# A change to a kernel

A Trainium2 kernel in Tile for eight cores. Each change is traced through the code before it is run; then its result is given, and at the end why.

## The inputs

The reference program's inputs, by name, type and shape, before any split over the cores:

~~~text
x: bfloat16 [8, 512, 32, 32]
L0_conv_Wq: bfloat16 [512, 512]
L0_conv_bq: bfloat16 [512]
L0_conv_Wk: bfloat16 [512, 512]
L0_conv_bk: bfloat16 [512]
L0_conv_Wv: bfloat16 [512, 512]
L0_conv_bv: bfloat16 [512]
L0_conv_Wp: bfloat16 [512, 512]
L0_conv_bp: bfloat16 [512]
L1_conv_g_w: bfloat16 [256, 512]
L1_conv_g_b: bfloat16 [256]
L1_conv_theta_w: bfloat16 [256, 512]
L1_conv_theta_b: bfloat16 [256]
L1_conv_phi_w: bfloat16 [256, 512]
L1_conv_phi_b: bfloat16 [256]
L1_conv_W_w: bfloat16 [512, 256]
L1_conv_W_b: bfloat16 [512]
L1_conv_gamma: bfloat16 [512]
L1_conv_beta: bfloat16 [512]
~~~

## The kernel

This version passes the check below.

~~~python
from contextlib import ExitStack
import concourse.bass as bass
import concourse.tile as tile
from concourse import mybir
from concourse.libnrt import (
    PhysicalAddress,
    get_dma_mask_from_physical,
    logical_to_physical_core_id,
)
from concourse.masks import make_identity
BF = mybir.dt.bfloat16
F32 = mybir.dt.float32
ALU = mybir.AluOpType
ACTF = mybir.ActivationFunctionType
AX = mybir.AxisListType
PE = mybir.EngineType.PE
DVE = mybir.EngineType.DVE
ACT = mybir.EngineType.Activation
POOL = mybir.EngineType.Pool
P = 128
NB = 8
C = 512
N = 1024
HALF = 512
EPS = 1e-5
RZ_LO = 1e-20
RZ_HI = 1e20
M_ALL = NB * N
WARM = 8
def input_shard_spec():
    return {"x": (("core_a", "core_b", "hbm"), None, None, None)}
def kernel(tc, ins, outs):
    nc = tc.nc
    with ExitStack() as ctx:
        _emit(ctx, tc, nc, ins, outs[0])
def _emit(ctx, tc, nc, ins, out):
    cp = ctx.enter_context(tc.tile_pool(name="consts", bufs=1))
    wk = ctx.enter_context(tc.tile_pool(name="work", bufs=2))
    psM = ctx.enter_context(tc.tile_pool(name="psM", bufs=2, space=bass.MemoryType.PSUM))
    psS_ctx = tc.tile_pool(name="psS", bufs=3, space=bass.MemoryType.PSUM)
    psS = psS_ctx.__enter__()
    late_pool = []
    xin = ins["x"][:].rearrange("b (k p) h w -> p (b k) (h w)", p=P)
    x = cp.tile([P, 4, N], BF, name="x")
    wkT = cp.tile([P, 4, C], BF, name="wkT")
    wqT = cp.tile([P, 4, C], BF, name="wqT")
    wvT = cp.tile([P, 4, C], BF, name="wvT")
    wpT = cp.tile([P, 4, C], BF, name="wpT")
    tpwT = cp.tile([P, 4, C], BF, name="tpwT")
    wwT = cp.tile([P, 2, C], BF, name="wwT")
    gwN = cp.tile([P, 2, C], BF, name="gwN")
    def wload(dst, src, lo, hi, base=0):
        nc.sync.dma_start_transpose(out=dst[:, :, base + lo:base + hi], in_=src[lo:hi, :])
    def col(name, key, k, eng):
        t = cp.tile([P, k], BF, name=name + "_b")
        eng.dma_start(out=t[:], in_=ins[key][:].rearrange("(k p) -> p k", p=P))
        return t
    warm = cp.tile([P, HALF], BF, name="warm")
    nc.vector.memset(warm[:], 0.0)
    wload(wkT, ins["L0_conv_Wk"], 0, 128)
    def xload(eng, k, hh):
        eng.dma_start(out=x[:, k:k + 2, hh * HALF:(hh + 1) * HALF], in_=xin[:, k:k + 2, hh * HALF:(hh + 1) * HALF])
    for k, hh in ((0, 0), (2, 0), (0, 1)):
        xload(nc.scalar, k, hh)
    wload(wqT, ins["L0_conv_Wq"], 0, 128)
    xload(nc.sync, 2, 1)
    bv = cp.tile([P, C], BF, name="bv")
    nc.scalar.dma_start(out=bv[:], in_=ins["L0_conv_bv"][:].unsqueeze(0).broadcast_to([P, C]))
    wload(wvT, ins["L0_conv_Wv"], 0, 256)
    wload(wkT, ins["L0_conv_Wk"], 128, 256)
    wload(wqT, ins["L0_conv_Wq"], 128, 256)
    wload(wkT, ins["L0_conv_Wk"], 256, 512)
    wload(wqT, ins["L0_conv_Wq"], 256, 512)
    wload(wvT, ins["L0_conv_Wv"], 256, 512)
    wload(wpT, ins["L0_conv_Wp"], 0, 512)
    wload(tpwT, ins["L1_conv_theta_w"], 0, 256)
    wload(tpwT, ins["L1_conv_phi_w"], 0, 256, base=256)
    wload(wwT, ins["L1_conv_W_w"], 0, 512)
    nc.sync.dma_start(out=gwN[:], in_=ins["L1_conv_g_w"][:].rearrange("(k p) c -> p k c", p=P))
    ident = cp.tile([P, P], BF, name="ident")
    make_identity(nc, ident[:])
    bk_b = col("bk", "L0_conv_bk", 4, nc.gpsimd)
    bq_b = col("bq", "L0_conv_bq", 4, nc.gpsimd)
    ones = cp.tile([P, P], BF, name="ones")
    nc.gpsimd.memset(ones[:], 1.0)
    mhalf = cp.tile([P, 1], F32, name="mhalf")
    nc.gpsimd.memset(mhalf[:], -0.5)
    late = [("bp", "L0_conv_bp", 4), ("gb", "L1_conv_g_b", 2), ("wb", "L1_conv_W_b", 4),
            ("gamma", "L1_conv_gamma", 4), ("beta", "L1_conv_beta", 4)]
    late_b = [col(n, k, w, nc.sync) for n, k, w in late]
    tpb = cp.tile([P, C], BF, name="tpb")
    nc.sync.dma_start(out=tpb[:, 0:256], in_=ins["L1_conv_theta_b"][:].unsqueeze(0).broadcast_to([P, 256]))
    nc.sync.dma_start(out=tpb[:, 256:512], in_=ins["L1_conv_phi_b"][:].unsqueeze(0).broadcast_to([P, 256]))
    def cast(name, t):
        f = cp.tile([P, t.shape[1]], F32, name=name)
        nc.vector.tensor_copy(f[:], t[:])
        return f
    K = [cp.tile([P, N], BF, name=f"K{p}") for p in range(4)]
    V = cp.tile([P, 8, 8, 66], BF, name="V")
    nc.gpsimd.memset(V[:, :, :, 64:65], 1.0)
    oT = cp.tile([P, 4, 8, P], BF, name="oT")
    O = [cp.tile([P, 4, HALF], BF, name=f"O{h}") for h in range(2)]
    x1 = [cp.tile([P, 4, HALF], BF, name=f"x1_{h}") for h in range(2)]
    tp = [cp.tile([P, C], BF, name=f"tp{i}") for i in range(8)]
    rz = cp.tile([P, 8, 8], F32, name="rz")
    z = [cp.tile([P, N], BF, name=f"z{j}") for j in range(4)]
    st = [cp.tile([P, 18 if j == 0 else 4], F32, name=f"st{j}") for j in range(4)]
    zall = [cp.tile([P, 7, N], BF, name=f"zall{j}") for j in range(4)]
    stall = [cp.tile([P, 8, 18 if j == 0 else 4], F32, name=f"stall{j}") for j in range(4)]
    Q = {}
    E = {}
    AVs = {}
    def mtile():
        return psM.tile([P, 512], F32, name="pm", tag="pm")
    def bank():
        return psS.tile([P, 2, 512], F32, name="s", tag="s")
    turn, wide = [0], [True]
    def tbank(seq=None):
        if not late_pool:
            return mtile()
        turn[0] += 1
        seq = seq or ("zt,pm,zt,zt,t,zt,pm,zt" if wide[0] else "t,pm,pm").split(",")
        tag = seq[turn[0] % len(seq)]
        if tag == "pm":
            return mtile()
        return late_pool[0].tile([P, 512], F32, name=tag, tag=tag, bufs=5 if tag == "zt" else 1)
    def acc(pm, ops, lo=0, hi=None):
        n = len(ops)
        for k in range(lo, n if hi is None else hi):
            nc.tensor.matmul(pm, lhsT=ops[k][0], rhs=ops[k][1], start=k == 0, stop=k == n - 1)
    def kops(p, h):
        return [(wkT[:, k, p * P:(p + 1) * P], x[:, k, h * HALF:(h + 1) * HALF]) for k in range(4)]
    def e_K(pm, p, h):
        nc.vector.tensor_scalar(out=K[p][:, h * HALF:(h + 1) * HALF], in0=pm,
                                scalar1=bk[:, p:p + 1], scalar2=None, op0=ALU.add)
    def u_K(p, h):
        pm = mtile()
        acc(pm[:], kops(p, h))
        e_K(pm[:], p, h)
    def qops(p, h):
        return [(wqT[:, k, p * P:(p + 1) * P], x[:, k, h * HALF:(h + 1) * HALF]) for k in range(4)]
    def e_Q(pm, p, h):
        Q[(p, h)] = q = wk.tile([P, HALF], BF, name="Q", tag="Q", bufs=3)
        nc.vector.tensor_scalar(out=q[:], in0=pm, scalar1=bq[:, p:p + 1], scalar2=None, op0=ALU.add)
    def u_Q(p, h):
        pm = mtile()
        acc(pm[:], qops(p, h))
        e_Q(pm[:], p, h)
    def vstep(pm, mb, c):
        acc(pm, [(x[:, k, mb * P:(mb + 1) * P], wvT[:, k, c * 256:(c + 1) * 256]) for k in range(4)])
    def e_V(pm, mb, c):
        nc.vector.tensor_tensor(
            out=V[:, mb:mb + 2, 4 * c:4 * c + 4, 0:64], in0=pm.rearrange("p (m h d) -> p m h d", m=2, d=64),
            in1=bv[:, c * 256:(c + 1) * 256].rearrange("p (h d) -> p h d", d=64).unsqueeze(1).broadcast_to([P, 2, 4, 64]),
            op=ALU.add)
    def new_E(p, h):
        E[(p, h)] = wk.tile([P, 8, 2, HALF], BF, name="E", tag="E", bufs=2)
    def qk(p, h, m):
        if m == 0:
            new_E(p, h)
        s = bank()
        q = Q[(p, h)]
        for j in range(2):
            nc.tensor.matmul(s[:, j, :], lhsT=K[p][64 * j:64 * j + 64, m * P:(m + 1) * P],
                             rhs=q[64 * j:64 * j + 64, :], start=True, stop=True)
        return s
    def ex(s, p, h, m):
        nc.scalar.activation(out=E[(p, h)][:, m, :, :], in_=s[:], func=ACTF.Exp, scale=0.125)
    def avv(pm):
        return pm[:, 0:260].rearrange("p (b d) -> p b d", d=65)
    def m_AV(pm, p, h, j, nbs):
        e = E[(p, h)]
        for nb in nbs:
            acc(avv(pm)[:, nb, :], [(e[:, m, j, nb * P:(nb + 1) * P], V[:, m, 2 * p + j, 0:65]) for m in range(8)])
    def e_AV(pm, p, h, j):
        hd = 2 * p + j
        r = rz[:, hd, 4 * h:4 * h + 4]
        nc.vector.reciprocal(out=r, in_=avv(pm)[:, :, 64])
        nc.vector.tensor_tensor(out=oT[:, p, 4 * h:4 * h + 4, j * 64:j * 64 + 64], in0=avv(pm)[:, :, 0:64],
                                in1=r.unsqueeze(2).broadcast_to([P, 4, 64]), op=ALU.mult)
    def u_AV(p, h, j):
        pm = tbank()
        m_AV(pm, p, h, j, range(4))
        e_AV(pm, p, h, j)
    def u_D(p, h):
        nc.sync.dma_start_transpose(out=O[h][:, p, :].rearrange("c (b n) -> c b n", n=P),
                                    in_=oT[:, p, 4 * h:4 * h + 4, :].rearrange("n b c -> n (b c)"))
    def u_T(p, h):
        pm = tbank().bitcast(BF)
        for nb in range(4):
            nc.tensor.transpose(pm[:, nb * P:(nb + 1) * P], oT[:, p, 4 * h + nb, :], ident[:])
        nc.vector.tensor_copy(O[h][:, p, :], pm[:, 0:512])
    def pops(oc, h):
        return [(wpT[:, k, oc * P:(oc + 1) * P], O[h][:, k, :]) for k in range(4)]
    def e_P(pm, oc, h):
        nc.vector.scalar_tensor_tensor(out=x1[h][:, oc, :], in0=pm, scalar=bp[:, oc:oc + 1],
                                       in1=x[:, oc, h * HALF:(h + 1) * HALF], op0=ALU.add, op1=ALU.add)
    def u_P(oc, h):
        pm = tbank()
        acc(pm[:], pops(oc, h))
        e_P(pm[:], oc, h)
    def tops(i):
        h, nb = divmod(i, 4)
        return [(x1[h][:, k, nb * P:(nb + 1) * P], tpwT[:, k, :]) for k in range(4)]
    def e_TP(pm, i):
        nc.vector.tensor_tensor(out=tp[i][:], in0=pm, in1=tpb[:], op=ALU.add)
    def u_TP(i):
        pm = tbank()
        acc(pm[:], tops(i))
        e_TP(pm[:], i)
    f = cp.tile([P, 2, 256], BF, name="f")
    okt = cp.tile([P, 64], F32, name="okt")
    cnt = cp.tile([P, 1], F32, name="cnt")
    badp = cp.tile([P, 1], BF, name="badp")
    badc = cp.tile([P, 1], F32, name="badc")
    badall = cp.tile([P, NB], F32, name="badall")
    flag = cp.tile([P, 1], mybir.dt.int32, name="flag")
    a2 = cp.tile([P, 2, C], BF, name="a2")
    A = [cp.tile([P, 4, P], BF, name=f"A{j}") for j in range(4)]
    epsv = cp.tile([P, 18], F32, name="epsv")
    nc.gpsimd.memset(epsv[:], 0.0)
    nc.gpsimd.memset(epsv[:, 2:3], M_ALL * EPS)
    after = cp.tile([P, 1], BF, name="after")
    after2 = cp.tile([P, 1], BF, name="after2")
    zc = cp.tile([P, N], BF, name="zc")
    wbz = cp.tile([P, 4], F32, name="wbz")
    def fops(cc):
        return [(tp[i][:, cc * P:(cc + 1) * P], tp[i][:, 256:512]) for i in range(8)]
    def e_f(pm, cc):
        if cc == 0:
            nc.vector.tensor_scalar(out=f[:, cc, :], in0=pm, scalar1=1.0 / N, scalar2=None, op0=ALU.mult)
        else:
            nc.scalar.activation(out=f[:, cc, :], in_=pm, func=ACTF.Copy, scale=1.0 / N)
    def aops(dc, lo, hi):
        return [(f[:, cc, dc * P:(dc + 1) * P], wwT[:, cc, lo:hi]) for cc in range(2)]
    def e_a2(pm, dc, lo, hi):
        if dc == 0:
            nc.vector.tensor_copy(a2[:, dc, lo:hi], pm)
        else:
            nc.scalar.copy(out=a2[:, dc, lo:hi], in_=pm)
    def slow_attention():
        for h in range(2):
            for p in range(4):
                if h == 0:
                    u_K(p, 0)
                    u_K(p, 1)
                u_Q(p, h)
                new_E(p, h)
                q, e = Q[(p, h)], E[(p, h)]
                nc.vector.tensor_scalar(out=q[:], in0=q[:], scalar1=0.125, scalar2=None, op0=ALU.mult)
                for j in range(2):
                    lo, hi = 64 * j, 64 * j + 64
                    for nb in range(4):
                        s = [tbank() for _ in range(2)]
                        nm = wk.tile([P, 2], F32, name="nm", tag="nm")
                        for c in range(2):
                            nc.tensor.matmul(s[c][:], lhsT=q[lo:hi, nb * P:(nb + 1) * P],
                                             rhs=K[p][lo:hi, c * HALF:(c + 1) * HALF], start=True, stop=True)
                            nc.vector.tensor_reduce(out=nm[:, c:c + 1], in_=s[c][:], axis=AX.X, op=ALU.max, negate=True)
                        nc.vector.tensor_tensor(out=nm[:, 0:1], in0=nm[:, 0:1], in1=nm[:, 1:2], op=ALU.min)
                        en = z[nb]
                        for c in range(2):
                            nc.scalar.activation(out=en[:, c * HALF:(c + 1) * HALF], in_=s[c][:], func=ACTF.Exp,
                                                 bias=nm[:, 0:1])
                        pt = tbank().bitcast(BF)
                        for m in range(8):
                            nc.tensor.transpose(pt[:, m * P:(m + 1) * P], en[:, m * P:(m + 1) * P], ident[:])
                        nc.scalar.copy(out=e[:, :, j, nb * P:(nb + 1) * P],
                                       in_=pt[:, 0:1024].rearrange("p (m n) -> p m n", n=P))
                u_AV(p, h, 0)
                u_AV(p, h, 1)
                u_T(p, h)
    def part(opsf, ids, hi):
        pms = []
        for i in ids:
            o = opsf(i)
            pm = tbank()[:, 0:o[0][1].shape[-1]]
            acc(pm, o, 0, hi)
            pms.append(pm)
        return pms
    def rest(opsf, evac, ids, pms, lo):
        for pm, i in zip(pms, ids):
            acc(pm, opsf(i), lo)
            evac(pm, i)
    zpm = {}
    def flag_check():
        rzf = rz[:].rearrange("p a b -> p (a b)")
        nc.vector.tensor_scalar(out=okt[:], in0=rzf, scalar1=RZ_LO, scalar2=None, op0=ALU.is_ge)
        nc.vector.scalar_tensor_tensor(out=okt[:], in0=rzf, scalar=RZ_HI, in1=okt[:], op0=ALU.is_le, op1=ALU.mult,
                                       accum_out=cnt[:])
        nc.vector.tensor_scalar(out=badp[:], in0=cnt[:], scalar1=64.0, scalar2=None, op0=ALU.is_lt)
    def flag_sum():
        pm = tbank()
        nc.tensor.matmul(pm[:, 0:1], lhsT=ones[:], rhs=badp[:], start=True, stop=True)
        nc.vector.tensor_copy(badc[:], pm[:, 0:1])
    def tail(first):
        p1, eP1 = (lambda oc: pops(oc, 1)), (lambda pm, oc: e_P(pm, oc, 1))
        if first:
            pa = part(p1, (0, 1), 3)
            u_T(3, 1)
            flag_check()
            pa += part(p1, (2, 3), 3)
            rest(p1, eP1, range(4), pa, 3)
        else:
            for oc in range(4):
                for h in range(2):
                    u_P(oc, h)
            for i in range(4):
                u_TP(i)
        pa = part(tops, (4, 5), 3)
        rest(tops, e_TP, (4, 5), pa, 3)
        u_TP(6)
        u_TP(7)
        if first:
            flag_sum()
        for cc in range(2):
            pm = part(fops, (cc,), 8)[0]
            e_f(pm, cc)
        wide[0] = False
        ident_z(0)
        a2_part(0, P)
        ident_z(1)
        A_part(0)
        a2_part(P, 2 * P)
        z_part(0)
        A_part(1)
        a2_part(2 * P, C)
        z_part(1)
        A_part(2)
        ident_z(2)
        A_part(3)
        ident_z(3)
        z_part(2)
        z_part(3)
        wide[0] = True
    def z_cols(j):
        return ((0, 0, HALF), (1, 0, 256), (1, 256, HALF)) if j == 0 else ((0, 0, HALF), (1, 0, HALF))
    def ident_z(j):
        zpm[j] = [tbank(["zt"]) for _ in z_cols(j)]
        for t, (h, lo, hi) in zip(zpm[j], z_cols(j)):
            nc.tensor.matmul(t[:, 0:hi - lo], lhsT=ident[:], rhs=x1[h][:, j, lo:hi], start=True, stop=False)
    def a2_part(lo, hi):
        for dc in range(2):
            pm = tbank()[:, 0:hi - lo]
            acc(pm, aops(dc, lo, hi))
            e_a2(pm, dc, lo, hi)
    def A_part(j):
        js = slice(j * P, (j + 1) * P)
        for i in range(2):
            pm = tbank()
            for k in range(2):
                acc(pm[:, k * P:(k + 1) * P],
                    [(gwN[:, dc, (2 * i + k) * P:(2 * i + k + 1) * P], a2[:, dc, js]) for dc in range(2)])
            src = pm[:, 0:2 * P].rearrange("p (k c) -> p k c", k=2)
            if i == 0 and j < 2:
                nc.vector.tensor_copy(A[j][:, 0:2, :], src)
                if j == 1:
                    nc.vector.tensor_tensor(out=stall[0][:, 7], in0=st[0][:], in1=epsv[:], op=ALU.add)
                    nc.vector.tensor_copy(after[:], A[1][:, 1, P - 1:P])
                continue
            if i == 1:
                acc(pm[:, 2 * P:2 * P + 1], [(a2[:, dc, js], late_b[1][:, dc:dc + 1]) for dc in range(2)])
            nc.scalar.copy(out=A[j][:, 2 * i:2 * i + 2, :], in_=src)
            if i == 1:
                if j == 1:
                    nc.scalar.copy(out=after2[:], in_=A[1][:, 3, P - 1:P])
                nc.scalar.activation(out=wbz[:, j:j + 1], in_=pm[:, 2 * P:2 * P + 1], func=ACTF.Identity,
                                     bias=wb[:, j:j + 1])
    def z_part(j):
        bias = wbz[:, j:j + 1]
        for q, (t, (h, lo, hi)) in enumerate(zip(zpm[j], z_cols(j))):
            pm = t[:, 0:hi - lo]
            for k in range(4):
                nc.tensor.matmul(pm, lhsT=A[j][:, k, :], rhs=x1[h][:, k, lo:hi], start=False, stop=k == 3)
            zs = z[j][:, h * HALF + lo:h * HALF + hi]
            if j == 0:
                nc.vector.bn_stats(out=st[0][:, 6 * q:6 * q + 6], in_=pm)
                nc.scalar.activation(out=zs, in_=pm, func=ACTF.Identity, bias=bias)
                continue
            sq = wk.tile([P, HALF], BF, name="sq", tag="sq")
            nc.scalar.activation(out=zs, in_=pm, func=ACTF.Identity, bias=bias, accum_out=st[j][:, h:h + 1])
            nc.scalar.activation(out=sq[:], in_=pm, func=ACTF.Square, bias=bias, accum_out=st[j][:, 2 + h:3 + h])
            if h == 1:
                nc.scalar.copy(out=stall[j][:, 7], in_=st[j][:])
        if j == 0:
            means = st[0][:].rearrange("p (g s) -> p g s", s=3)[:, :, 1]
            nc.vector.tensor_scalar(out=means, in0=means, scalar1=bias, scalar2=None, op0=ALU.add)
    def split(ops, evac, cost):
        box = []
        def one():
            box.append(mtile())
            acc(box[0][:, 0:ops()[0][1].shape[-1]], ops(), 0, 2)
        def two():
            o = ops()
            pm = box[0][:, 0:o[0][1].shape[-1]]
            acc(pm, o, 2)
            evac(pm)
        return [(cost / 2, one), (cost / 2, two)]
    def av1(p, h, j, last):
        box = []
        def one():
            box.append(mtile())
            m_AV(box[0], p, h, j, (0, 1))
        def two():
            m_AV(box[0], p, h, j, (2, 3))
            e_AV(box[0], p, h, j)
            if last:
                u_D(p, h)
        return [(0.58, one), (0.58, two)]
    def av_(p, h):
        return av1(p, h, 0, False) + av1(p, h, 1, True)
    def Us(ops, evac):
        return split(ops, evac, 1.05)
    def UK_(p, h):
        return Us(lambda: kops(p, h), lambda pm: e_K(pm, p, h))
    def UQ_(p, h):
        return Us(lambda: qops(p, h), lambda pm: e_Q(pm, p, h))
    def UP(oc, h):
        return Us(lambda: pops(oc, h), lambda pm: e_P(pm, oc, h))
    def UTP(i):
        return Us(lambda: tops(i), lambda pm: e_TP(pm, i))
    def UV(mb, c):
        box = []
        def one():
            box.append(mtile())
            vstep(box[0][:, 0:256], mb, c)
        def two():
            vstep(box[0][:, 256:512], mb + 1, c)
            e_V(box[0][:], mb, c)
        return [(0.53, one), (0.53, two)]
    VA = [UV(mb, 0) for mb in (0, 2, 4, 6)]
    VB = [UV(mb, 1) for mb in (0, 2, 4, 6)]
    memo = {}
    def once(fn):
        def get(*a):
            if (fn, a) not in memo:
                memo[(fn, a)] = fn(*a)
            return memo[(fn, a)]
        return get
    av, UK, UQ = once(av_), once(UK_), once(UQ_)
    fill = {
        0: UK(1, 0) + UK(1, 1) + UQ(1, 0) + VA[0] + VA[1] + VA[2] + VA[3],
        1: UK(2, 0) + UK(2, 1) + UQ(2, 0) + VB[0] + av(0, 0),
        2: UK(3, 0) + UK(3, 1) + UQ(3, 0) + VB[1] + VB[2] + av(1, 0),
        3: VB[3] + UQ(0, 1) + av(2, 0),
        4: UQ(1, 1) + av(3, 0) + UQ(2, 1),
        5: UQ(3, 1) + av(0, 1) + UP(0, 0) + UP(1, 0),
        6: UP(2, 0) + UP(3, 0) + av(1, 1) + UTP(0) + UTP(1),
        7: UTP(2) + av(2, 1),
    }
    units = []
    for kk in range(8):
        total = sum(c for c, _ in fill[kk])
        at = 0.0
        for c, u in fill[kk]:
            at += c
            units.append((8 * kk + 8.0 * at / total - 0.01, u))
    units += [(64, lambda: u_TP(3))]
    with tc.manual_schedule(engines={PE, DVE, ACT}):
        wps = bank()
        for i in range(WARM):
            nc.tensor.matmul(wps[:, i % 2, :], lhsT=warm[:, 0:P], rhs=warm[:], start=True, stop=True)
        pid = nc.partition_id()
        bk = cast("bk", bk_b)
        bq = cast("bq", bq_b)
        u_K(0, 0)
        u_Q(0, 0)
        u_K(0, 1)
        done = 0
        cast_late = False
        for t0 in range(0, 64, 3):
            ts = [(t // 8 % 4, t // 32, t % 8) for t in range(t0, min(t0 + 3, 64))]
            ss = [qk(*t) for t in ts]
            for s, t in zip(ss, ts):
                ex(s, *t)
            if t0 >= 15 and not cast_late:
                cast_late = True
                bp, gb, wb, gamma, beta = [cast(n, t) for (n, _, _), t in zip(late, late_b)]
                nc.vector.tensor_scalar(out=gamma[:, 1:4], in0=gamma[:, 1:4], scalar1=float(M_ALL) ** 0.5, scalar2=None,
                                        op0=ALU.mult)
            while done < len(units) and units[done][0] <= min(t0 + 3, 64):
                units[done][1]()
                done += 1
        psS_ctx.__exit__(None, None, None)
        late_pool.append(ctx.enter_context(tc.tile_pool(name="psT", bufs=1, space=bass.MemoryType.PSUM)))
        u_AV(3, 1, 0)
        u_AV(3, 1, 1)
        tail(True)
    gate = cp.tile([P, 3], BF, name="gate")
    nc.gpsimd.tensor_copy(gate[:], O[1][:, 0:3, HALF - 1])
    near = (1, 2, 3)
    engines = {}
    p0 = logical_to_physical_core_id(0, 0)
    for r in range(1, NB):
        engines[r] = get_dma_mask_from_physical(logical_to_physical_core_id(r, 0), p0).bit_count()
    def exchange(first):
        shared = [t[:] for t in zall] + [t[:, 0:7] for t in stall] + ([badall[:]] if first else [])
        with tc.collective(replica_groups=[list(range(NB))], shared_outs=shared, sems=16 if first else 15) as cc:
            s_st, s_a, s_b, s_loc = cc.sems[0:4], cc.sems[4:8], cc.sems[8:12], cc.sems[12]
            s_c, s_d = cc.sems[13], cc.sems[14]
            if first:
                cc.remote_dma_broadcast_einops(badall[:].unsqueeze(2), badc[:], remote_sem=cc.sems[15],
                                               repeat="R p f -> S p R f")
            for arm in tc.SwitchCoreId([POOL], n=128):
                me = int(arm) % 128
                r = arm.logical % 8
                dst = logical_to_physical_core_id(arm.logical - r, arm.node_id_4)
                pa = PhysicalAddress.from_phys(dst, node_id=arm.node_id_4)
                if r == 0:
                    cc.wait_entry_barrier(synchronizes=shared)
                    continue
                mask = get_dma_mask_from_physical(me, dst)
                to = dict(pid=pa.pnc, routing_id=pa.rid, dma_engine_mask=mask, local_sem=s_loc)
                for j in range(4):
                    cc.remote_dma(stall[j][:, r - 1], st[j][:], remote_sem=s_st[j], **to)
                    src = None
                    if j == 0 and r > 1:
                        src = (after, after, after2, after2, z[1], z[1])[r - 2][:, 0:1]
                    elif j:
                        src = stall[j][:, 7, 0:1]
                        if r not in near and j < 3:
                            src = A[3][:, 3, P - 1:P] if j == 1 else z[3][:, HALF - 1:HALF]
                    if src is not None:
                        nc.gpsimd.tensor_copy(gate[:, 0:1], src)
                    sem = s_d if j == 0 and r == 1 else s_a[j] if r in near else s_c if j == 0 and r >= 6 else s_b[j]
                    cc.remote_dma(zall[j][:, r - 1, :], z[j][:], remote_sem=sem, **to)
                cc.wait_inc(s_loc, 8 * mask.bit_count(), acquire_for_writing=[t[:] for t in st + z],
                            block_collective=True)
            n_st = sum(engines.values())
            n_a = sum(engines[r] for r in near)
            n_b = n_st - n_a
            if first:
                cc.wait_inc(cc.sems[15], 16, acquire=[badall[:]])
                nc.vector.tensor_reduce(out=flag[:], in_=badall[:], axis=AX.X, op=ALU.max)
            with tc.If(pid == 0):
                ov = out[:].rearrange("b (k p) h w -> k p b (h w)", p=P)
                with tc.manual_schedule(engines={DVE, POOL}):
                    mids, scs = {}, {}
                    def store(j, b, lo, w, dst):
                        (nc.sync if first else nc.gpsimd).dma_start(out=ov[j, :, b, lo:lo + w], in_=dst[:, lo:lo + w])
                    def chain_a(j):
                        cc.wait_inc(s_st[j], n_st, acquire=[stall[j][:, 0:7]])
                        tot = wk.tile([P, 2], F32, name="tot", tag="tot")
                        rstd = wk.tile([P, 1], F32, name="rstd", tag="rstd")
                        if j == 0:
                            nc.vector.bn_aggr(out=tot[:], in_=stall[j][:].rearrange("p r s -> p (r s)"))
                            mean, var = 1.0, tot[:, 1:2]
                        else:
                            nc.vector.tensor_reduce(out=tot[:], in_=stall[j][:].rearrange("p r (s h) -> p s r h", h=2),
                                                    axis=AX.XY, op=ALU.add)
                            mean = 1.0 / M_ALL
                            v = wk.tile([P, 1], F32, name="var", tag="var")
                            nc.vector.scalar_tensor_tensor(out=v[:], in0=tot[:, 0:1], scalar=1.0 / M_ALL,
                                                           in1=tot[:, 0:1], op0=ALU.mult, op1=ALU.mult)
                            nc.vector.scalar_tensor_tensor(out=v[:], in0=tot[:, 1:2], scalar=M_ALL * EPS, in1=v[:],
                                                           op0=ALU.add, op1=ALU.subtract)
                            var = v[:]
                        nc.gpsimd.tensor_tensor(out=rstd[:], in0=var, in1=mhalf[:], op=ALU.pow)
                        mg = wk.tile([P, 1], F32, name="mg", tag="mg")
                        nc.vector.scalar_tensor_tensor(out=mg[:], in0=tot[:, 0:1], scalar=mean,
                                                       in1=gamma[:, j:j + 1], op0=ALU.mult, op1=ALU.mult)
                        mids[j] = rstd, mg
                        if j == 0:
                            for lo in range(0, N, HALF):
                                nc.vector.tensor_scalar(out=zc[:, lo:lo + HALF], in0=z[0][:, lo:lo + HALF],
                                                        scalar1=tot[:, 0:1], scalar2=gamma[:, 0:1],
                                                        op0=ALU.subtract, op1=ALU.mult)
                            for lo in range(0, N, HALF):
                                nc.vector.tensor_scalar(out=K[0][:, lo:lo + HALF], in0=zc[:, lo:lo + HALF],
                                                        scalar1=rstd[:], scalar2=beta[:, 0:1], op0=ALU.mult,
                                                        op1=ALU.add)
                                store(0, 0, lo, HALF, K[0])
                    def chain_b(j):
                        rstd, mg = mids[j]
                        scs[j] = sc = wk.tile([P, 2], F32, name="sc", tag="sc")
                        if j == 0:
                            nc.gpsimd.tensor_tensor(out=sc[:, 0:1], in0=rstd[:], in1=gamma[:, 0:1], op=ALU.mult)
                            nc.gpsimd.tensor_tensor(out=mg[:], in0=rstd[:], in1=mg[:], op=ALU.mult)
                            nc.gpsimd.tensor_tensor(out=sc[:, 1:2], in0=mg[:], in1=beta[:, 0:1], op=ALU.subtract)
                            return
                        nc.vector.tensor_tensor(out=sc[:, 0:1], in0=rstd[:], in1=gamma[:, j:j + 1], op=ALU.mult)
                        nc.vector.scalar_tensor_tensor(out=sc[:, 1:2], in0=rstd[:], scalar=mg[:],
                                                       in1=beta[:, j:j + 1], op0=ALU.mult, op1=ALU.subtract)
                    chain_a(0)
                    chain_b(0)
                    for j in range(4):
                        sc = scs[j]
                        for b in range(NB):
                            if j < 3 and b == (7 if j == 0 else 6):
                                chain_a(j + 1)
                            if 0 < j < 3 and b == 7:
                                chain_b(j + 1)
                            if b == 1:
                                if j == 0:
                                    cc.wait_inc(s_d, engines[1], acquire=[zall[0][:, 0:1, :]])
                                else:
                                    cc.wait_inc(s_a[j], n_a, acquire=[zall[j][:, 0:3, :]])
                            if b == 2 and j == 0:
                                cc.wait_inc(s_a[0], n_a - engines[1], acquire=[zall[0][:, 1:3, :]])
                            if b == 4:
                                if j == 0:
                                    cc.wait_inc(s_b[0], n_b // 2, acquire=[zall[0][:, 3:5, :]])
                                else:
                                    cc.wait_inc(s_b[j], n_b, acquire=[zall[j][:, 3:7, :]])
                            if b == 6 and j == 0:
                                cc.wait_inc(s_c, n_b // 2, acquire=[zall[0][:, 5:7, :]])
                            if j == 0 and b == 0:
                                continue
                            src = z[j][:] if b == 0 else zall[j][:, b - 1, :]
                            dst = K[j][:] if b == 0 else src
                            nc.vector.tensor_scalar(out=dst, in0=src, scalar1=sc[:, 0:1], scalar2=sc[:, 1:2],
                                                    op0=ALU.mult, op1=ALU.subtract)
                            store(j, b, 0, N, dst)
                            if j == 0 and b == 7:
                                chain_b(1)
    exchange(True)
    bad = nc.values_load(flag[0:1, 0:1], engines=[PE, DVE, ACT, POOL])
    with tc.If(bad):
        with tc.manual_schedule(engines={PE, DVE, ACT}):
            slow_attention()
            tail(False)
        exchange(False)
~~~

## The check

Each version is built for the chip and then run in the instruction-level simulator with its race detector on. The run must end, and the outputs must be finite and agree with the reference within bounds. A version can fail by a data race, a semaphore race, a deadlock, NaN or inf, wrong values, a read of memory that it has not written, or a refusal by the build. The simulator fills memory that was never written with NaN and refuses most reads of bytes that still belong to an earlier tile. Tile gives a tile its slot at its first write; tiles of one tag take their slots in the order in which the code first writes them, while other ready work may be reordered; a deadlock over slots is found when the kernel is built.

## Change 1, to the kernel above

~~~diff
--- before.py
+++ after.py
@@ -36,8 +36,9 @@
 def _emit(ctx, tc, nc, ins, out):
     cp = ctx.enter_context(tc.tile_pool(name="consts", bufs=1))
     wk = ctx.enter_context(tc.tile_pool(name="work", bufs=2))
-    psM = ctx.enter_context(tc.tile_pool(name="psM", bufs=2, space=bass.MemoryType.PSUM))
-    psS_ctx = tc.tile_pool(name="psS", bufs=3, space=bass.MemoryType.PSUM)
+    psM_ctx = tc.tile_pool(name="psM", bufs=4, space=bass.MemoryType.PSUM)
+    psM = psM_ctx.__enter__()
+    psS_ctx = tc.tile_pool(name="psS", bufs=2, space=bass.MemoryType.PSUM)
     psS = psS_ctx.__enter__()
     late_pool = []
     xin = ins["x"][:].rearrange("b (k p) h w -> p (b k) (h w)", p=P)
@@ -111,6 +112,8 @@
     E = {}
     AVs = {}
     def mtile():
+        if late_pool:
+            return late_pool[0].tile([P, 512], F32, name="pm", tag="pm", bufs=2)
         return psM.tile([P, 512], F32, name="pm", tag="pm")
     def bank():
         return psS.tile([P, 2, 512], F32, name="s", tag="s")
@@ -140,7 +143,7 @@
     def qops(p, h):
         return [(wqT[:, k, p * P:(p + 1) * P], x[:, k, h * HALF:(h + 1) * HALF]) for k in range(4)]
     def e_Q(pm, p, h):
-        Q[(p, h)] = q = wk.tile([P, HALF], BF, name="Q", tag="Q", bufs=3)
+        Q[(p, h)] = q = wk.tile([P, HALF], BF, name="Q", tag="Q", bufs=4)
         nc.vector.tensor_scalar(out=q[:], in0=pm, scalar1=bq[:, p:p + 1], scalar2=None, op0=ALU.add)
     def u_Q(p, h):
         pm = mtile()
@@ -385,77 +388,75 @@
         if j == 0:
             means = st[0][:].rearrange("p (g s) -> p g s", s=3)[:, :, 1]
             nc.vector.tensor_scalar(out=means, in0=means, scalar1=bias, scalar2=None, op0=ALU.add)
-    def split(ops, evac, cost):
-        box = []
+    SYNC = mybir.DependencyInfo(mybir.DependencyClass.Sync, mybir.DependencyReason.DATA)
+    fence = cp.tile([P, 1], F32, name="fence")
+    def half(pms, ops, rows):
+        last = []
+        for (pm, first), os_, (lo, hi) in zip(pms, ops, rows):
+            last.append([(pm[:, c0:c1], l[lo:hi], r[lo:hi], first and i == 0, i == len(os_) - 1)
+                         for i, (c0, c1, l, r) in enumerate(os_)])
+        insts = []
+        for pair_ in zip(*last):
+            for o, l, r, st_, sp in pair_:
+                insts.append(nc.tensor.matmul(o, lhsT=l, rhs=r, start=st_, stop=sp, skip_group_check=True))
+        return insts
+    def pair(ua, ub):
+        box = {}
+        top, bot = (0, 64), (64, 128)
         def one():
-            box.append(mtile())
-            acc(box[0][:, 0:ops()[0][1].shape[-1]], ops(), 0, 2)
+            box["pm"] = pms = [mtile(), mtile()]
+            box["ops"] = [ua[0](), ub[0]()]
+            ins_ = half([(pms[0][:], True), (pms[1][:], True)], box["ops"], (top, bot))
+            box["f"] = nc.gpsimd.memset(fence[:], 0.0)
+            for i in ins_[-2:]:
+                tc.add_manual_dep(box["f"].ins, i.ins.name, SYNC, reason="row tiles share a bank")
         def two():
-            o = ops()
-            pm = box[0][:, 0:o[0][1].shape[-1]]
-            acc(pm, o, 2)
-            evac(pm)
-        return [(cost / 2, one), (cost / 2, two)]
-    def av1(p, h, j, last):
-        box = []
-        def one():
-            box.append(mtile())
-            m_AV(box[0], p, h, j, (0, 1))
-        def two():
-            m_AV(box[0], p, h, j, (2, 3))
-            e_AV(box[0], p, h, j)
-            if last:
-                u_D(p, h)
-        return [(0.58, one), (0.58, two)]
-    def av_(p, h):
-        return av1(p, h, 0, False) + av1(p, h, 1, True)
-    def Us(ops, evac):
-        return split(ops, evac, 1.05)
-    def UK_(p, h):
-        return Us(lambda: kops(p, h), lambda pm: e_K(pm, p, h))
-    def UQ_(p, h):
-        return Us(lambda: qops(p, h), lambda pm: e_Q(pm, p, h))
-    def UP(oc, h):
-        return Us(lambda: pops(oc, h), lambda pm: e_P(pm, oc, h))
-    def UTP(i):
-        return Us(lambda: tops(i), lambda pm: e_TP(pm, i))
+            pms, (oa, ob) = box["pm"], box["ops"]
+            ins_ = half([(pms[1][:], False), (pms[0][:], False)], [ob, oa], (top, bot))
+            for i in ins_[:2]:
+                tc.add_manual_dep(i.ins, box["f"].ins.name, SYNC, reason="row tiles share a bank")
+            ua[1](pms[0][:])
+            ub[1](pms[1][:])
+        return one, two
+    def full(ops):
+        return [(0, HALF, l, r) for l, r in ops]
+    def UK(p, h):
+        return (lambda: full(kops(p, h))), (lambda pm: e_K(pm, p, h))
+    def UQ(p, h):
+        return (lambda: full(qops(p, h))), (lambda pm: e_Q(pm, p, h))
+    def UP(oc):
+        return (lambda: full(pops(oc, 0))), (lambda pm: e_P(pm, oc, 0))
+    def UT(i):
+        return (lambda: full(tops(i))), (lambda pm: e_TP(pm, i))
     def UV(mb, c):
-        box = []
-        def one():
-            box.append(mtile())
-            vstep(box[0][:, 0:256], mb, c)
-        def two():
-            vstep(box[0][:, 256:512], mb + 1, c)
-            e_V(box[0][:], mb, c)
-        return [(0.53, one), (0.53, two)]
-    VA = [UV(mb, 0) for mb in (0, 2, 4, 6)]
-    VB = [UV(mb, 1) for mb in (0, 2, 4, 6)]
-    memo = {}
-    def once(fn):
-        def get(*a):
-            if (fn, a) not in memo:
-                memo[(fn, a)] = fn(*a)
-            return memo[(fn, a)]
-        return get
-    av, UK, UQ = once(av_), once(UK_), once(UQ_)
-    fill = {
-        0: UK(1, 0) + UK(1, 1) + UQ(1, 0) + VA[0] + VA[1] + VA[2] + VA[3],
-        1: UK(2, 0) + UK(2, 1) + UQ(2, 0) + VB[0] + av(0, 0),
-        2: UK(3, 0) + UK(3, 1) + UQ(3, 0) + VB[1] + VB[2] + av(1, 0),
-        3: VB[3] + UQ(0, 1) + av(2, 0),
-        4: UQ(1, 1) + av(3, 0) + UQ(2, 1),
-        5: UQ(3, 1) + av(0, 1) + UP(0, 0) + UP(1, 0),
-        6: UP(2, 0) + UP(3, 0) + av(1, 1) + UTP(0) + UTP(1),
-        7: UTP(2) + av(2, 1),
-    }
-    units = []
-    for kk in range(8):
-        total = sum(c for c, _ in fill[kk])
-        at = 0.0
-        for c, u in fill[kk]:
-            at += c
-            units.append((8 * kk + 8.0 * at / total - 0.01, u))
-    units += [(64, lambda: u_TP(3))]
+        return (lambda: [(b * 256, b * 256 + 256, x[:, k, (mb + b) * P:(mb + b + 1) * P], wvT[:, k, c * 256:(c + 1) * 256])
+                         for b in range(2) for k in range(4)]), (lambda pm: e_V(pm, mb, c))
+    def av(p, h):
+        def go():
+            for j in range(2):
+                pm = mtile()
+                m_AV(pm, p, h, j, range(4))
+                e_AV(pm, p, h, j)
+            u_D(p, h)
+        return go
+    plan = [
+        ("S A1 S B1 S A2 S B2 S C1 S S C2 S",
+         dict(A=pair(UK(1, 0), UK(1, 1)), B=pair(UQ(1, 0), UK(2, 0)), C=pair(UV(0, 0), UV(2, 0)))),
+        ("S A1 S B1 S A2 S B2 S S a S S",
+         dict(A=pair(UV(4, 0), UV(6, 0)), B=pair(UK(2, 1), UQ(2, 0)), a=av(0, 0))),
+        ("S A1 S B1 S A2 S B2 S S a S S",
+         dict(A=pair(UK(3, 0), UK(3, 1)), B=pair(UQ(3, 0), UV(0, 1)), a=av(1, 0))),
+        ("S A1 S B1 S A2 S B2 S S a S S",
+         dict(A=pair(UV(2, 1), UV(4, 1)), B=pair(UV(6, 1), UQ(0, 1)), a=av(2, 0))),
+        ("S A1 S S a q S S A2 S S B1 S",
+         dict(A=pair(UQ(1, 1), UQ(2, 1)), B=pair(UP(0), UP(1)), a=av(3, 0), q=lambda: u_Q(3, 1))),
+        ("S B2 S R1 S S a S S R2 S S",
+         dict(R=pair(UP(2), UP(3)), a=av(0, 1))),
+        ("S T1 S S a S S T2 S S S",
+         dict(T=pair(UT(0), UT(1)), a=av(1, 1))),
+        ("S U1 S S a S S S S S U2",
+         dict(U=pair(UT(2), UT(3)), a=av(2, 1))),
+    ]
     with tc.manual_schedule(engines={PE, DVE, ACT}):
         wps = bank()
         for i in range(WARM):
@@ -466,22 +467,25 @@
         u_K(0, 0)
         u_Q(0, 0)
         u_K(0, 1)
-        done = 0
-        cast_late = False
-        for t0 in range(0, 64, 3):
-            ts = [(t // 8 % 4, t // 32, t % 8) for t in range(t0, min(t0 + 3, 64))]
-            ss = [qk(*t) for t in ts]
-            for s, t in zip(ss, ts):
-                ex(s, *t)
-            if t0 >= 15 and not cast_late:
-                cast_late = True
+        acts = {}
+        for kk, (seq, units) in enumerate(plan):
+            acts.update(units)
+            m = 0
+            if kk == 1:
                 bp, gb, wb, gamma, beta = [cast(n, t) for (n, _, _), t in zip(late, late_b)]
                 nc.vector.tensor_scalar(out=gamma[:, 1:4], in0=gamma[:, 1:4], scalar1=float(M_ALL) ** 0.5, scalar2=None,
                                         op0=ALU.mult)
-            while done < len(units) and units[done][0] <= min(t0 + 3, 64):
-                units[done][1]()
-                done += 1
+            for tok in seq.split():
+                if tok == "S":
+                    ex(qk(kk % 4, kk // 4, m), kk % 4, kk // 4, m)
+                    m += 1
+                elif len(tok) == 2:
+                    acts[tok[0]][int(tok[1]) - 1]()
+                else:
+                    acts[tok]()
+            assert m == 8
         psS_ctx.__exit__(None, None, None)
+        psM_ctx.__exit__(None, None, None)
         late_pool.append(ctx.enter_context(tc.tile_pool(name="psT", bufs=1, space=bass.MemoryType.PSUM)))
         u_AV(3, 1, 0)
         u_AV(3, 1, 1)
~~~

### Trace

1. The hunks, in order.
 - Pools: `psM` goes from 2 to 4 one-bank slots and `psS` from 3 to 2 two-bank slots. `psM` gets its own context handle.
 - `mtile`: once `late_pool` exists, tag `pm` comes from `psT` with `bufs=2`.
 - `e_Q`: tag `Q` goes from 3 to 4 slots.
 - `split`, `av1`, `UV` and `fill` are replaced by `half`, `pair`, `full` and `plan`. Each K=128 matmul becomes two K=64 row-tile matmuls. A Pool memset of `fence` stands between the halves, with manual Sync edges.
 - The main loop now walks the `plan` strings, and `psM` is closed before `psT` opens.

2. PSUM space. Early: 4·1 + 2·2 = 8 banks. Late: `psM` and `psS` are both exited, `psS` (the inner one) first, and `psT` holds `zt` 5 + `t` 1 + `pm` 2 = 8 banks. `slow_attention` reaches `u_K` and `u_Q` after `late_pool` is filled, so no tile is taken from the closed pool. This closes.

3. Row tiles and banks. Can two row tiles write one bank together? In `one`, pms[0] gets rows 0:64 only and pms[1] rows 64:128 only. In `two` they swap: `[(pms[1][:], False), (pms[0][:], False)]` with `(top, bot)`. The PSUM page of the Trainium skill states that writes of different row tiles into one bank are not kept apart by the chip, so the swap needs a wait. The fence has edges to `ins_[-2:]` of `one`, the last write to each bank. The first two matmuls of `two`, one per bank, have edges to the fence. The call is made with the later instruction first and the earlier one's name second, in both uses, so the edges agree. Matmuls complete in program order, so the last two cover the rest. Successive fence memsets write one tile on Pool, which Tile tracks. `qk` puts j=0 and j=1 in separate banks. This closes.

4. Accumulation flags. For `UK`, op 0 in `one` has start=True and clears the bank's bits on all four quadrants, since M=128. Ops 1..3 add, and `two` has start=False throughout and adds. For `UV` the list has 8 ops: i=0..3 to columns 0:256 and i=4..7 to columns 256:512. Only i=0 starts; i=4 would find clear bits and overwrite, and i=5..7 would add. As a list this is right.

5. Data order of the plan. Step 0 finishes K1, Q(1,0), K(2,0), V(0,0) and V(2,0). Step 1 finishes V(4,0), V(6,0), K(2,1) and Q(2,0) before `a`=av(0,0), whose heads 0 and 1 lie in c=0. av(2,0) in step 3 needs c=1: `UV(0,1)` from step 2, the others from step 3, where `B2` precedes `a`. O[0] is complete after av(3,0), before `B1` of step 4. x1[0] is complete after `R2`, before `T1`. `E` has two slots: E(2,0) is opened in step 2, after av(0,0) in step 1. In step 4 the Qs live are (0,1), (3,1), (1,1) and (2,1), four slots. `bp` is cast at kk=1, before `UP`. These orders hold.

6. Slots of `pm`. Step 0: `A1` and `B1` hold 4, `A2` and `B2` release them, then `C1` takes 2. Step 4: `A1` holds 2, `a` uses the other 2 and evacuates them, then `q` takes one. Does `q` wait on `A2`, which comes later on PE? With slots taken from the free ones, it gets a bank released by `e_AV`, so no cycle. Step 5: `R1` holds 2 and `a` takes 2. Steps 6 and 7 are alike. No cycle shows.

7. The loop of `half` with real lengths: `for pair_ in zip(*last)`. For `pair(UK(1,0), UK(1,1))` the lists have 4 and 4 entries, so 8 matmuls are issued. For `pair(UV(0,0), UV(2,0))` they have 8 and 8, so 16. Step 2 has `B=pair(UQ(3, 0), UV(0, 1))`: `full(qops(3,0))` has 4 entries and the UV list 8. What happens to entries 4..7? `zip` stops at the shorter list. Four trips run, with UV entries i=0..3, all to columns 0:256. Entries 4..7, the block b=1 in columns 256:512, are never issued.

8. Does `two` make them up? It calls `half` with `[ob, oa]`, again 8 and 4 entries, and is again cut at 4. Columns 256:512 of that pm receive no matmul in either half. Then `ub[1](pms[1][:])` runs `e_V(pm, 0, 1)`, which reads `pm.rearrange("p (m h d) -> p m h d", m=2, d=64)`, all 512 columns. m=1 is columns 256:512. Nothing under this tile wrote them.

9. What do those bytes hold? By step 2 the four `psM` slots have carried initial K and Q tiles, all pairs of steps 0 and 1, and av(0,0). The bank therefore has another tile's data in columns 256:512, and the check refuses most reads of bytes that belong to an earlier tile. Had a bank been fresh there, the bytes would be NaN. Step 3 repeats the fault with `pair(UV(6, 1), UQ(0, 1))`, 8 against 4.

10. Legality of the new operands: lhsT [64,128] and rhs [64,512] both start at partition 0 or 64; outputs are 256 or 512 fp32 columns inside one bank; Pool writes only SBUF. `fence` adds 32 bytes a partition. Nothing is refused here on the printed lines.

11. Weighing. The truncated zip acts on every schedule, at the first `e_V` of step 2, before any value reaches an output. The wrong V values would follow from it but are met later. The slot question in step 6 is only a possibility. The forecast is a refused read of PSUM columns that the current tile never wrote.

Verdict before the run: it reads memory that it has not written, or goes out of bounds (chance of passing: 4 in 100).

### Result

The version read memory that it had not written, or went out of bounds.

~~~text
concourse.bass_interp.WorkerFailure: Worker process crashed during simulation: 1 (exit code 1), 2 (exit code 1), 3 (exit code 1), 4 (exit code 1), 5 (exit code 1), 6 (exit code 1), 7 (exit code 1), 8 (exit code 1)
Worker 1 raised RuntimeError: Attempt to read data for psum tensor pm_566 (id: 38) accessed memory that's potentially conflicting with
- pm_388 (line 117, id: 21)
- pm_501 (line 117, id: 30)
~~~

## Trying a fix

Steps 7 to 9 found it: `pm_566` is likely the `UV(0, 1)` tile. Its columns 256:260 likely still belong to `pm_501`, an AV tile, and 260:512 to `pm_388`. `half` must issue both whole lists, which also mends `pair(UV(6, 1), UQ(0, 1))`.

~~~diff
--- before.py
+++ after.py
@@ -397,7 +397,9 @@
                          for i, (c0, c1, l, r) in enumerate(os_)])
         insts = []
-        for pair_ in zip(*last):
-            for o, l, r, st_, sp in pair_:
-                insts.append(nc.tensor.matmul(o, lhsT=l, rhs=r, start=st_, stop=sp, skip_group_check=True))
+        for k in range(max(len(t) for t in last)):
+            for t in last:
+                if k < len(t):
+                    o, l, r, st_, sp = t[k]
+                    insts.append(nc.tensor.matmul(o, lhsT=l, rhs=r, start=st_, stop=sp, skip_group_check=True))
         return insts
     def pair(ua, ub):
~~~

Each half of a 4-against-8 pair now issues 12 matmuls, so columns 256:512 are written before `e_V`. The first two still name one bank each. The last two now both write the V bank, but in-order completion on PE covers the shorter list. Space and slots are unchanged. The risk is a later fault in steps 4 to 7 of the plan or in the late pool, which the stopped run never reached. Chance of passing: 77 in 100.

The patched version passed the check.

The pass confirms that issuing both whole lists removes the refusal, and that the later `plan` steps and the late pool bring no failure. It does not confirm the reading of `pm_501` and `pm_388`; the patched version was not run on a chip. The patch cures the fault. It gives up the row-tile partner for entries 4 to 7 of the longer list; pairing units of equal length in `plan` would be another place to mend.

## Why change 1 failed

The deciding rule is the check's own: most reads of bytes that still belong to an earlier tile are refused, and the read by `e_V` here is one of them. An evacuation may read only columns that have been written under its own tile; here only the matmuls write them. Before the change each V unit ran alone: `one` and `two` each called `vstep` on their own 256 columns, and `e_V` followed, so no partner's length could cut the work.

A chip (not run) would be harmed: the code gives `V` stale sums for blocks 1 and 7 of heads 4 to 7.

The trace in hindsight. The forecast was right, by the right cause. Steps 7 and 8 decided it, and step 9 named the refusal correctly.

Step 10 is false in "rhs [64,512]" as a statement for all operands: the `UV` units use `wvT[:, k, c * 256:(c + 1) * 256]`, so their rhs is [64,256]. The finding does not depend on it. Step 1 also says too much with "Each K=128 matmul": `av`, `u_K(0, 0)`, `u_K(0, 1)`, `u_Q(0, 0)` and `q` keep K=128, and only the units passed to `pair` are cut into row tiles.

Step 6 rested on slots being taken from the free ones; the run reached simulation, so the build found no slot deadlock there. The second short pair, `UV(6, 1)` with `UQ(0, 1)`, was not reached in the message; the patched version issues all its entries too.

To carry over. When a change interleaves two operation lists with `zip`, count the entries of every pair passed in; a shorter partner silently drops the rest of the longer list, and the evacuation may then read columns that nothing wrote under its tile.
